# A change to a kernel

A Trainium2 kernel in raw Bass. Each change is traced through the code before it is run; then its result is given, and at the end why.

## The inputs

From the reference program:

~~~python
kernel_name = 'mk_adaln_d1_jaxref_r8_7c9596'
~~~

The reference program's inputs, by name, type and shape:

~~~text
L0_attn_x: float32 [4, 1024, 128]
L0_attn_W_q: float32 [128, 128]
L0_attn_W_k: float32 [128, 128]
L0_attn_W_v: float32 [128, 128]
L0_attn_W_o: float32 [128, 128]
L0_attn_gn_weight: float32 [128]
L0_attn_gn_bias: float32 [128]
L0_ffn_router_w: float32 [8, 128]
L0_ffn_router_b: float32 [8]
L0_ffn_w1: float32 [8, 512, 128]
L0_ffn_b1: float32 [8, 512]
L0_ffn_w2: float32 [8, 128, 512]
L0_ffn_b2: float32 [8, 128]
L0_ffn_ln_w: float32 [128]
L0_ffn_ln_b: float32 [128]
L0_c: float32 [4, 128]
L0_wmod: float32 [128, 768]
~~~

## The kernel

This version passes the check below. Parts that the changes do not touch are left out, as marked.

~~~python
from contextlib import ExitStack
import numpy as np
import concourse.bass as bass
from concourse import mybir
F32 = mybir.dt.float32
I32 = mybir.dt.int32
ACT = mybir.ActivationFunctionType
ALU = mybir.AluOpType
AX = mybir.AxisListType
P = 128
HEADS = 16
DH = P // HEADS
BATCHES = 4
SEQ = 1024
TILES = BATCHES * SEQ // P
TPB = SEQ // P
C = 64
CPT = P // C
GROUPS = 4
HPG = HEADS // GROUPS
EXPERTS = 8
FF = 512
FC = FF // P
TOKENS = TILES * P
TOP_K = 2
SLOTS = 256
NS = SLOTS // P
REGION = TOKENS + SLOTS
NOWHERE = 8 * TOKENS
ROW = P + 1
WIDE = 4
RING = 4
STEPS = -(-(TOP_K * TOKENS // SLOTS + EXPERTS - 1) // RING) * RING
EPS = 1e-5
EPS_FFN = 1e-12
def shape_constants():
    gamma = 1.0 - 2.0 ** (-5.0 - np.arange(HEADS, dtype=np.float64))
    head = np.arange(P) // DH
    j, i = np.arange(C)[:, None], np.arange(C)[None, :]
    decay = np.where(i >= j, gamma[:, None, None] ** np.maximum(i - j, 0), 0.0) / np.sqrt(DH)
    decay = np.tile(decay.transpose(1, 0, 2).reshape(C, HEADS * C), (CPT, 1))
    qdec = np.tile(gamma[head][:, None] ** (np.arange(C)[None, :] + 1) / np.sqrt(DH), (1, CPT))
    kdec = np.zeros((P, CPT, P))
    for c in range(CPT):
        kdec[c * C:(c + 1) * C, c] = gamma[head][None, :] ** (C - 1 - np.arange(C)[:, None])
    same = (head[:, None] == head[None, :]).astype(np.float64)
    n = np.arange(TILES * CPT)
    last = n % (TPB * CPT) == TPB * CPT - 1
    tables = {
        "ident": np.eye(P),
        "same_head": same,
        "head_mean": same / DH,
        "decay": decay,
        "qdec": qdec,
        "kdec": kdec.reshape(P, -1),
        "lane": (np.arange(P)[:, None] % 32 // DH == np.arange(HPG)[None, :]),
        "carry": np.where(last[None, :], 0.0, gamma[head][:, None] ** C),
        "keep": np.tile(1.0 - last[None, CPT - 1::CPT], (P, 1)),
        "before": (np.arange(P)[:, None] < np.arange(P)[None, :]),
        "ones": np.ones((P, P)),
        "region": np.tile(REGION * np.arange(EXPERTS)[None, :], (P, 1)),
        "token": np.arange(P)[:, None] + P * np.arange(TILES)[None, :],
        "rank": np.tile(np.arange(EXPERTS, 0, -1.0)[None, :], (P, 1)),
    }
    return {k: np.ascontiguousarray(v, np.float32) for k, v in tables.items()}
def plan_tables():
    e = np.arange(EXPERTS)
    tables = {
        "fill": np.tile(SLOTS * np.arange(TOKENS // SLOTS), EXPERTS),
        "upto": (e[None, :] <= e[:, None]).ravel(),
        "step": np.repeat(np.arange(STEPS), EXPERTS),
        "index": np.arange(STEPS),
        "start": REGION * e,
    }
    return {k: np.ascontiguousarray(v, np.float32) for k, v in tables.items()}
WEIGHTS = [("wqT", P), ("wkT", P), ("wvT", P), ("wkT2", P), ("woT", P), ("wmod", 6 * P), ("cT", BATCHES),
           ("gn_w", 1), ("gn_b", 1), ("rwT", EXPERTS), ("r_b", EXPERTS), ("ln_w", P), ("ln_b", P)]
EXPERT_COLS = FF + FC * P + FC + P
def offsets(widths):
    at, out = 0, {}
    for name, n in widths:
        out[name] = (at, at + n)
        at += n
    return out, at
def build(nc, x, weights, consts, experts, plan, out):
    const_at, const_cols = offsets([(k, v.shape[1]) for k, v in shape_constants().items()])
    weight_at, weight_cols = offsets(WEIGHTS)
    plan_at, plan_cols = offsets([(k, len(v)) for k, v in plan_tables().items()])
    dispatch = nc.dram_tensor("dispatch", (EXPERTS * REGION + SLOTS, ROW), F32).ap()
    returned = nc.dram_tensor("returned", (TOP_K * TOKENS, P), F32).ap()
    with ExitStack() as ctx:
        def sb(name, cols, parts=P, dtype=F32):
            return ctx.enter_context(nc.sbuf_tensor(name, [parts, cols], dtype))
        def sem(name):
            return ctx.enter_context(nc.semaphore(name))
        CONST = sb("CONST", const_cols)
        WGT = sb("WGT", weight_cols)
        def const(name):
            return CONST[:, const_at[name][0]:const_at[name][1]]
        def wgt(name):
            return WGT[:, weight_at[name][0]:weight_at[name][1]]
        X = sb("X", TILES * P)
        YT = sb("YT", TILES * P)
        ROWS = [sb(f"ROWS_{k}", TILES * ROW) for k in range(TOP_K)]
        CHOICE = sb("CHOICE", TOP_K * TILES)
# ... lines 106 to 116 left out
        MOD = sb("MOD", BATCHES * 4 * P)
        gate = sb("gate", 2 * BATCHES * P)
        WOG = sb("WOG", BATCHES * P)
        LNW, LNB = sb("LNW", BATCHES * P), sb("LNB", BATCHES * P)
# ... lines 121 to 124 left out
        hT = [sb(f"hT_{p}", P) for p in range(2)]
        qS = [sb(f"qS_{p}", P) for p in range(2)]
        Qm = [sb(f"Qm_{p}", HPG * P) for p in range(2)]
        KV = [sb(f"KV_{p}", 2 * P) for p in range(2)]
        Kd = [sb(f"Kd_{p}", CPT * P) for p in range(2)]
        Qd = [sb(f"Qd_{p}", P) for p in range(2)]
        PR = [sb(f"PR_{p}", HEADS * C) for p in range(2)]
        ySB = [sb(f"ySB_{p}", P) for p in range(2)]
        UM = sb("UM", CPT * P)
        STATE = [sb(f"STATE_{n}", P) for n in range(4)]
# ... lines 135 to 138 left out
        BE = TPB * EXPERTS
        route = sb("route", 4 * BE)
        CHOSEN = sb("CHOSEN", BE)
        CHOSEN_BEFORE = sb("CHOSEN_BEFORE", BE + EXPERTS)
        topv = sb("topv", 4 * TPB)
        slotf = sb("slotf", TOP_K * TPB)
        SLOT = sb("SLOT", TOP_K * TILES, dtype=I32)
        PLAN = sb("PLAN", plan_cols, 1)
        plan_w = sb("plan_w", 4 * EXPERTS + 2 * STEPS * EXPERTS + 4 * STEPS + EXPERTS * (TOKENS // SLOTS), 1)
        STEP_START = sb("STEP_START", STEPS, 1, I32)
        STEP_EXPERT = sb("STEP_EXPERT", STEPS, 1, I32)
        FILLED = sb("FILLED", EXPERTS, 1, I32)
        PADDING = sb("PADDING", NS * ROW)
        IN = [sb(f"IN_{r}", NS * ROW) for r in range(RING)]
        EW = [sb(f"EW_{r}", EXPERT_COLS) for r in range(RING)]
        DEST = [sb(f"DEST_{p}", NS, dtype=I32) for p in range(2)]
        INT = [sb(f"INT_{p}", SLOTS) for p in range(2)]
        HID = [sb(f"HID_{f}", SLOTS) for f in range(FC)]
        RES = [sb(f"RES_{p}", SLOTS) for p in range(2)]
        tick = sb("tick", 2)
        BACK = [sb(f"BACK_{p}", TOP_K * WIDE * P) for p in range(2)]
        fin = [sb(f"fin_{p}", WIDE * P) for p in range(2)]
        fstat = sb("fstat", TILES * 6)
        bank = [ctx.enter_context(nc.psum_tensor(f"bank{n}", [P, 512], F32)) for n in range(8)]
        TB, QB, KB, YB = bank[0], bank[1], bank[2], bank[3]
        SC = bank[4:8]
        x_loaded = [sem(f"x_loaded{b}") for b in range(BATCHES)]
        const_loaded, wgt_loaded = sem("const_loaded"), sem("wgt_loaded")
        dve_chain, act_step, pool_step, silu_ready = sem("dve_chain"), sem("act_step"), sem("pool_step"), sem("silu_ready")
# ... lines 168 to 170 left out
        h0_ready, h0T_ready, hT_ready = sem("h0_ready"), sem("h0T_ready"), sem("hT_ready")
        q_ready, kv_ready, qm_ready = sem("q_ready"), sem("kv_ready"), sem("qm_ready")
        kvs_ready, qd_ready = sem("kvs_ready"), sem("qd_ready")
        sc_ready, p_ready = sem("sc_ready"), sem("p_ready")
        u_ready, um_ready, s_ready = sem("u_ready"), sem("um_ready"), sem("s_ready")
        y_ready, ysb_ready, yT_ready, YT_ready = sem("y_ready"), sem("ysb_ready"), sem("yT_ready"), sem("YT_ready")
# ... lines 177 to 196 left out
        def need(eng, s, value):
            if isinstance(value, int) and value <= 0:
                return
            eng.wait_ge(s, value)
        def tile_loop(eng, step):
            step(0, 0)
            step(1, 1)
            with eng.Fori(1, TILES // 2 - 1) as pair:
                step(2 * pair, 0)
                step(2 * pair + 1, 1)
            step(TILES - 2, 0)
            step(TILES - 1, 1)
        def group_loop(eng, step):
            step(0, 0)
            step(1, 1)
            with eng.Fori(1, TILES // WIDE // 2 - 1) as pair:
                step(2 * pair, 0)
                step(2 * pair + 1, 1)
            step(TILES // WIDE - 2, 0)
            step(TILES // WIDE - 1, 1)
        def expert_loop(eng, step):
            for r in range(RING):
                step(r, r)
            with eng.Fori(1, STEPS // RING - 1) as turn:
                for r in range(RING):
                    step(RING * turn + r, r)
            for r in range(RING):
                step(STEPS - RING + r, r)
        def cols(tensor, t, n=P):
            return tensor[:, t * n:(t + 1) * n] if isinstance(t, int) else tensor[:, bass.ds(t * n, n)]
        def last_tile(t):
            return isinstance(t, int) and t == TILES - 1
        def first_tile(t):
            return isinstance(t, int) and t == 0
        @block.sync
        def _(sp):
            x_v = x.rearrange("b (n p) d -> p b n d", p=P)
            for b in range(BATCHES):
                sp.dma_start(X[:, b * SEQ:(b + 1) * SEQ].rearrange("p (n d) -> p n d", d=P), x_v[:, b])\
                  .then_inc(x_loaded[b], 16)
                if b == 0:
                    sp.dma_start(WGT[:, :], weights).then_inc(wgt_loaded, 16)
                    sp.dma_start(CONST[:, :], consts).then_inc(const_loaded, 16)
            sp.dma_start(PLAN[:, :], plan).then_inc(plan_loaded, 16)
            sp.wait_ge(plan_ready, 3)
            for e in range(EXPERTS):
                end = sp.value_load(FILLED[0:1, e:e + 1], min_val=e * REGION, max_val=e * REGION + TOKENS)
                sp.dma_start(dispatch[bass.ds(end, SLOTS), :].rearrange("(n p) d -> p n d", p=P),
                             PADDING[:, :].rearrange("p (n d) -> p n d", d=ROW)).then_inc(padded, 16)
            sp.dma_start(dispatch[EXPERTS * REGION:, :].rearrange("(n p) d -> p n d", p=P),
                         PADDING[:, :].rearrange("p (n d) -> p n d", d=ROW)).then_inc(padded, 16)
            sp.wait_ge(padded, 16 * (EXPERTS + 1))
            def load_weights(i, r):
                need(sp, res_ready, i - RING + 1)
                e = sp.value_load(cols(STEP_EXPERT, i, 1), min_val=0, max_val=EXPERTS - 1)
                sp.dma_start(EW[r][:, :], experts[bass.ds(e, 1)].rearrange("a p n -> p (a n)")).then_inc(ew_loaded[r], 16)
            def load_rows(i, r):
                start = sp.value_load(cols(STEP_START, i, 1), min_val=0, max_val=EXPERTS * REGION)
                sp.dma_start(IN[r][:, :].rearrange("p (n d) -> p n d", d=ROW),
                             dispatch[bass.ds(start, SLOTS), :].rearrange("(n p) d -> p n d", p=P))\
                  .then_inc(in_loaded[r], 16)
            def load_step(i, r):
                if not (isinstance(i, int) and i < RING):
                    load_weights(i, r)
                load_rows(i, r)
            for r in range(RING):
                load_weights(r, r)
            sp.wait_ge(scattered, 16 * TOP_K * TILES)
            expert_loop(sp, load_step)
            for p in range(2):
                sp.wait_ge(sent_back[p], 16 * NS * STEPS // 2)
            back_v = returned.rearrange("(k g n p) d -> g p k n d", k=TOP_K, n=WIDE, p=P)
            out_v = out.rearrange("b (g n p) d -> (b g) p n d", n=WIDE, p=P)
            def at_group(view, g):
                return view[g] if isinstance(g, int) else view[bass.ds(g, 1)]
            def load_back(g, p):
                need(sp, sum_b, WIDE * (g - 1))
                dst = BACK[p][:, :].rearrange("p (k n d) -> p k n d", k=TOP_K, d=P)
                for k in range(TOP_K):
                    src = back_v[g][:, k] if isinstance(g, int) else \
                        back_v[bass.ds(g, 1), :, k].rearrange("g p n d -> p (g n) d")
                    sp.dma_start(dst[:, k], src).then_inc(back_loaded[p], 16)
            def store(g, p):
                need(sp, fin_ready, g + 1)
                dst = out_v[g] if isinstance(g, int) else out_v[bass.ds(g, 1)].rearrange("g p n d -> p (g n) d")
                sp.dma_start(dst, fin[p][:, :].rearrange("p (n d) -> p n d", d=P)).then_inc(stored[p], 16)
            group_loop(sp, load_back)
            group_loop(sp, store)
            for p in range(2):
                sp.wait_ge(stored[p], 16 * TILES // WIDE // 2)
        @block.gpsimd
        def _(pool):
            nc.gpsimd.memset(minus_half[:, :], -0.5).then_inc(pool_step, 1)
            nc.gpsimd.memset(STATE[0][:, :], 0.0).then_inc(pool_step, 1)
            nc.gpsimd.memset(CHOSEN_BEFORE[:, :], 0.0).then_inc(pool_step, 1)
            nc.gpsimd.memset(tick[:, :], 0.0).then_inc(pool_step, 1)
            nc.gpsimd.memset(PADDING[:, :], 0.0).then_inc(pool_step, 1)
            pool.wait_ge(pool_step, 5)
            pad = PADDING[:, :].rearrange("p (n d) -> p n d", d=ROW)
            nc.gpsimd.memset(pad[:, :, P:ROW], float(NOWHERE)).then_inc(pool_step, 1)
            step = [0]
            def rsqrt(dst, src):
                step[0] += 1
                pool.wait_ge(var_ready, step[0])
                n = dst.shape[1]
                nc.gpsimd.tensor_tensor(dst, src, minus_half[:, 0:n], ALU.pow).then_inc(rstd_ready, 1)
            for b in range(BATCHES):
                rsqrt(rstd1[:, b * TPB:(b + 1) * TPB], var[:, b * TPB:(b + 1) * TPB])
            rsqrt(gsc[:, 0:BATCHES], gsc[:, BATCHES:2 * BATCHES])
            for b in range(BATCHES):
                at = slice(b * TPB, (b + 1) * TPB)
                rsqrt(rstd2[:, at], var[:, at])
            for b in range(BATCHES):
                pool.wait_ge(slot_ready, b + 1)
                pool.wait_ge(row_ready, 2 * TOP_K * (b + 1))
                for n in range(TPB):
                    t = b * TPB + n
                    for k in range(TOP_K):
                        at = (b * TOP_K + k) * TPB + n
                        nc.gpsimd.indirect_dma_start(
                            dispatch, bass.IndirectOffsetOnAxis(SLOT[:, at:at + 1], 0),
                            ROWS[k][:, t * ROW:(t + 1) * ROW], None).then_inc(scattered, 16)
            def send_back(i, r):
                p = r % 2
                need(pool, tick_done, i)
                need(pool, res_ready, i + 1)
                nc.gpsimd.tensor_tensor(tick[:, 0:1], tick[:, 1:2], tick[:, 1:2], ALU.add).then_inc(tick_done, 1)
                for n in range(NS):
                    nc.gpsimd.indirect_dma_start(
                        returned, bass.IndirectOffsetOnAxis(DEST[p][:, n:n + 1], 0),
                        RES[p][:, n * P:(n + 1) * P], None,
                        bounds_check=TOP_K * TOKENS - 1, oob_is_err=False).then_inc(sent_back[p], 16)
            expert_loop(pool, send_back)
            rsqrt(rstd1[:, :], var[:, :])
        @block.scalar
        def _(act):
            act.wait_ge(wgt_loaded, 16)
            nc.scalar.activation(silu[:, 0:BATCHES], wgt("cT"), ACT.Exp, scale=-1.0).then_inc(act_step, 1)
            def front(u, p):
                need(act, h0T_ready, u + 1)
                need(act, kv_ready, u - 1)
                nc.scalar.activation(hT[p][:, :], TB[:, 0:P], ACT.Identity, bias=cols(shiftT, u, 1),
                                     scale=cols(scaleT, u, 1)).then_inc(hT_ready, 1)
            def queries(u, p):
                need(act, q_ready, u + 1)
                need(act, qd_ready, u - 1)
                nc.scalar.activation(qS[p][:, :], QB[:, 0:P], ACT.Copy)
                need(act, sc_ready, 4 * (u - 1))
                for a in range(HPG):
                    dst = Qm[p][:, :].rearrange("q (c a i) -> q c a i", c=CPT, a=HPG)[:, :, a, :]
                    last = nc.scalar.activation(dst, QB[:, 0:P].rearrange("q (c i) -> q c i", c=CPT), ACT.Copy,
                                                scale=const("lane")[:, a:a + 1])
                last.then_inc(qm_ready, 1)
            def y_back(t):
                need(act, yT_ready, t + 1)
                nc.scalar.activation(cols(YT, t), TB[:, 0:P], ACT.Copy).then_inc(YT_ready, 1)
            def step(t, p):
                if not last_tile(t):
                    front(t + 1, 1 - p)
                if not first_tile(t):
                    y_back(t - 1)
                if not last_tile(t):
                    queries(t + 1, 1 - p)
            act.wait_ge(const_loaded, 16)
            act.wait_ge(mod_read, 2)
            front(0, 0)
            queries(0, 0)
            tile_loop(act, step)
            y_back(TILES - 1)
            act.wait_ge(gn_ready, 1)
            act.wait_ge(YT_ready, TILES)
            def norm_y(g, p):
                need(act, att_ready, g - 1)
                for n in range(WIDE):
                    t = g * WIDE + n
                    last = nc.scalar.activation(yn[p][:, n * P:(n + 1) * P], cols(YT, t), ACT.Identity,
                                                bias=cols(gb_t, t, 1), scale=cols(ga_t, t, 1))
                last.then_inc(yn_ready, 1)
            group_loop(act, norm_y)
            for b in range(BATCHES):
                for p in range(2):
                    g = 2 * b + p
                    act.wait_ge(h2T_ready, g + 1)
                    need(act, lg_ready, g - 1)
                    nc.scalar.activation(h2t[p][:, :], bank[2 + p][:, :], ACT.Copy).then_inc(h2t_ready, 1)
                    for k in range(TOP_K):
                        dst = ROWS[k][:, g * WIDE * ROW:(g + 1) * WIDE * ROW].rearrange("p (n d) -> p n d", d=ROW)
                        nc.scalar.activation(dst[:, :, 0:P], h2[p][:, :].rearrange("p (n d) -> p n d", d=P), ACT.Copy)\
                            .then_inc(row_ready, 1)
                act.wait_ge(exp_in, b + 1)
                nc.scalar.activation(topv[:, 3 * TPB:4 * TPB], topv[:, 2 * TPB:3 * TPB], ACT.Exp).then_inc(exp_out, 1)
            def gelu(i, r):
                for f in range(FC):
                    need(act, hid_ps, i * FC + f + 1)
                    if f == 0:
                        need(act, moe_ready, i)
                    nc.scalar.activation(HID[f][:, :], bank[f][:, 0:SLOTS], ACT.Gelu,
                                         bias=EW[r][:, FF + FC * P + f:FF + FC * P + f + 1]).then_inc(hid_ready, 1)
            expert_loop(act, gelu)
            act.wait_ge(last_ready, 1)
            def normalise_sum(g, p):
                need(act, fin_ready, g - 1)
                need(act, stored[p], (g - p) * 8)
                for n in range(WIDE):
                    t = g * WIDE + n
                    at = t * ROW
                    src = ROWS[0][:, at:at + P] if isinstance(t, int) else ROWS[0][:, bass.ds(at, P)]
                    last = nc.scalar.activation(fin[p][:, n * P:(n + 1) * P], src, ACT.Identity,
                                                bias=cols(mean1, t, 1), scale=cols(rstd1, t, 1))
                last.then_inc(fin_a, 1)
            group_loop(act, normalise_sum)
        @block.tensor
        def _(pe):
# ... lines 410 to 416 left out
            for b in range(BATCHES):
                mm(bank[b][:, :], cols(silu_bc, b), wgt("wmod")[:, 2 * P:6 * P],
                   start=True, stop=True).then_inc(mod_ready, 1)
            def transpose_in(u, p):
                need(pe, h0_ready, u + 1)
                need(pe, YT_ready, u - 2)
                if isinstance(u, int) and u == 1:
                    pe.wait_ge(hT_ready, 1)
                nc.tensor.transpose(TB[:, 0:P], h0[p][:, :], const("ident")).then_inc(h0T_ready, 1)
            def project(u, p):
                need(pe, hT_ready, u + 1)
                need(pe, qm_ready, u)
                mm(QB[:, 0:P], wgt("wqT"), hT[p][:, :], start=True, stop=True).then_inc(q_ready, 1)
                need(pe, kvs_ready, u)
                mm(KB[:, 0:P], wgt("wkT"), hT[p][:, :], start=True, stop=True)
                mm(KB[:, P:3 * P], hT[p][:, :], WGT[:, weight_at["wvT"][0]:weight_at["wkT2"][1]],
                   start=True, stop=True, skip_group_check=True).then_inc(kv_ready, 1)
            def scores(t, p):
                need(pe, qm_ready, t + 1)
                need(pe, kvs_ready, t + 1)
                for g in range(GROUPS):
                    need(pe, p_ready, GROUPS * (t - 1) + g + 1)
                    rows = slice(32 * g, 32 * g + 32)
                    for c in range(CPT):
                        last = mm(SC[g][c * C:(c + 1) * C, 0:HPG * C], KV[p][rows, c * C:(c + 1) * C],
                                  Qm[p][rows, c * HPG * C:(c + 1) * HPG * C], start=True, stop=True)
                    last.then_inc(sc_ready, 1)
            def y_transpose(t, p):
                need(pe, ysb_ready, t + 1)
                need(pe, hT_ready, min(t + 3, TILES) if isinstance(t, int) else t + 3)
                nc.tensor.transpose(TB[:, 0:P], ySB[p][:, :], const("ident")).then_inc(yT_ready, 1)
            def state_updates(t, p):
                need(pe, ysb_ready, t)
                for c in range(CPT):
                    last = mm(YB[:, (1 + c) * P:(2 + c) * P], Kd[p][:, c * P:(c + 1) * P], KV[p][:, P:2 * P],
                              start=True, stop=True, skip_group_check=True)
                last.then_inc(u_ready, 1)
            def outputs(t, p):
                need(pe, um_ready, 2 * t + 2)
                need(pe, qd_ready, t + 1)
                need(pe, p_ready, GROUPS * (t + 1))
                need(pe, s_ready, 2 * t + 1)
                for c in range(CPT):
                    mm(YB[c * C:(c + 1) * C, 0:P], Qd[p][:, c * C:(c + 1) * C], STATE[(2 * p + c) % 4][:, :],
                       start=True, stop=False, skip_group_check=True)
                for h in range(HEADS):
                    for c in range(CPT):
                        rows = slice(c * C, (c + 1) * C)
                        last = mm(YB[rows, h * DH:(h + 1) * DH], PR[p][rows, h * C:(h + 1) * C],
                                  KV[p][rows, P + h * DH:P + (h + 1) * DH], start=False, stop=True,
                                  skip_group_check=True)
                last.then_inc(y_ready, 1)
            def step(t, p):
                if not last_tile(t):
                    transpose_in(t + 1, 1 - p)
                scores(t, p)
                if not first_tile(t):
                    y_transpose(t - 1, 1 - p)
                if not last_tile(t):
                    project(t + 1, 1 - p)
                state_updates(t, p)
                outputs(t, p)
            pe.wait_ge(const_loaded, 16)
            pe.wait_ge(mod_read, 2 + BATCHES)
            transpose_in(0, 0)
            project(0, 0)
            pe.wait_ge(pool_step, 6)
            tile_loop(pe, step)
            y_transpose(TILES - 1, 1)
            pe.wait_ge(gmean_ready, 1)
            mm(bank[4][:, 0:2 * BATCHES], const("head_mean"), gn[:, :], start=True, stop=True).then_inc(gmean_ready, 1)
            def attend(g, p):
                need(pe, yn_ready, g + 1)
                need(pe, x2_ready, g - 1)
                b = g // 2
                for n in range(WIDE):
                    last = mm(bank[p][:, n * P:(n + 1) * P], yn[p][:, n * P:(n + 1) * P], cols(WOG, b), start=True,
                              stop=True, skip_group_check=True)
                last.then_inc(att_ready, 1)
# ... lines 496 to 504 left out
                        last = nc.tensor.transpose(bank[2 + p][:, at], h2[p][:, at], const("ident"))
# ... lines 506 to 523 left out
            def transpose_rows(r):
                for n in range(NS):
                    last = nc.tensor.transpose(bank[4 + r % 2][:, n * P:(n + 1) * P], IN[r][:, n * ROW:n * ROW + P],
                                               const("ident"))
                last.then_inc(inT_ps, 1)
            def expert_step(i, r):
                p = r % 2
                for f in range(FC):
                    if f == 0:
                        need(pe, inT_ready, i + 1)
                    need(pe, hid_ready, (i - 1) * FC + f + 1)
                    mm(bank[f][:, 0:SLOTS], EW[r][:, f * P:(f + 1) * P], INT[p][:, :], start=True, stop=True)\
                        .then_inc(hid_ps, 1)
# ... lines 537 to 547 left out
            def loaded(s, r, turn):
                pe.wait_ge(s[r], 16 * (turn + 1))
            def ring_round(turn, last):
                for r in range(RING):
                    i = RING * turn + r
                    loaded(ew_loaded, r, turn)
                    expert_step(i, r)
                    if not (last and r == RING - 1):
                        rn = (r + 1) % RING
                        loaded(in_loaded, rn, turn + (r == RING - 1))
                        transpose_rows(rn)
                    second_layer(i, r)
# ... lines 560 to 566 left out
        def _(dve):
            v = nc.vector
            chain = [0]
            def link(ins):
                chain[0] += 1
                ins.then_inc(dve_chain, 1)
                dve.wait_ge(dve_chain, chain[0])
            def moments(stats, mean, variance, tmp, eps):
                s = stats.rearrange("p (t s) -> p t s", s=6)
                link(v.tensor_tensor(tmp, s[:, :, 1], s[:, :, 4], ALU.subtract))
                link(v.tensor_tensor(mean, s[:, :, 1], s[:, :, 4], ALU.add))
                link(v.tensor_scalar(mean, mean, 0.5, None, ALU.mult))
                link(v.tensor_tensor(tmp, tmp, tmp, ALU.mult))
                link(v.tensor_tensor(variance, s[:, :, 2], s[:, :, 5], ALU.add))
                link(v.tensor_scalar(variance, variance, 1.0 / P, eps, ALU.mult, ALU.add))
                v.scalar_tensor_tensor(out=variance, in0=tmp, scalar=0.25, in1=variance, op0=ALU.mult,
                                       op1=ALU.add).then_inc(var_ready, 1)
            def per_batch(ap):
                return ap.unsqueeze(2).broadcast_to((P, BATCHES, TPB))
# ... lines 586 to 611 left out
            def clamp_gate(k):
                g = mod[:, :, k, :]
                hi = gate[:, BATCHES * P:].rearrange("p (b d) -> p b d", b=BATCHES)
                link(v.scalar_tensor_tensor(out=hi, in0=g, scalar=-1.0, in1=g, op0=ALU.mult, op1=ALU.max))
                link(v.tensor_scalar(hi, hi, 0.25, None, ALU.max))
                link(v.tensor_scalar(three(gate), g, 0.0, 2.0, ALU.is_ge, ALU.mult))
                link(v.scalar_tensor_tensor(out=gate[:, 0:BATCHES * P], in0=gate[:, 0:BATCHES * P], scalar=-1.0,
                                            in1=gate[:, BATCHES * P:], op0=ALU.add, op1=ALU.mult))
# ... lines 620 to 624 left out
            link(v.tensor_scalar(mod[:, :, 2, :], mod[:, :, 2, :], 1.0, None, ALU.add))
            def normalise(u, p):
                need(dve, h0T_ready, u - 1)
                v.tensor_scalar(h0[p][:, :], cols(X, u), cols(mean1, u, 1), cols(rstd1, u, 1), ALU.subtract,
                                ALU.mult).then_inc(h0_ready, 1)
            def keys_values(u, p):
                need(dve, y_ready, u - 1)
                need(dve, kv_ready, u + 1)
                v.tensor_copy(KV[p][:, :], KB[:, 0:2 * P])
                v.tensor_tensor(Kd[p][:, :].rearrange("q (c d) -> q c d", c=CPT),
                                KB[:, 2 * P:3 * P].unsqueeze(1).broadcast_to((P, CPT, P)),
                                const("kdec").rearrange("q (c d) -> q c d", c=CPT), ALU.mult).then_inc(kvs_ready, 1)
                need(dve, qm_ready, u + 1)
                v.tensor_tensor(Qd[p][:, :], qS[p][:, :], const("qdec"), ALU.mult).then_inc(qd_ready, 1)
            def mask(t, p):
                for g in range(GROUPS):
                    need(dve, sc_ready, GROUPS * t + g + 1)
                    at = slice(g * HPG * C, (g + 1) * HPG * C)
                    v.tensor_tensor(PR[p][:, at], SC[g][:, 0:HPG * C], const("decay")[:, at], ALU.mult)\
                     .then_inc(p_ready, 1)
            def y_out(t, p):
                need(dve, yT_ready, t - 1)
                need(dve, y_ready, t + 1)
                v.tensor_copy(ySB[p][:, :], YB[:, 0:P]).then_inc(ysb_ready, 1)
            def states(t, p):
                need(dve, u_ready, t + 1)
                v.tensor_tensor(UM[:, 0:P], YB[:, P:2 * P], const("same_head"), ALU.mult).then_inc(um_ready, 1)
                v.scalar_tensor_tensor(out=UM[:, P:2 * P], in0=YB[:, 2 * P:3 * P], scalar=cols(const("keep"), t, 1),
                                       in1=const("same_head"), op0=ALU.mult, op1=ALU.mult).then_inc(um_ready, 1)
                for c in range(CPT):
                    if c == 0:
                        need(dve, um_ready, 2 * t + 2)
                    else:
                        need(dve, s_ready, 2 * t + 1)
                    v.scalar_tensor_tensor(out=STATE[(2 * p + c + 1) % 4][:, :], in0=STATE[(2 * p + c) % 4][:, :],
                                           scalar=cols(const("carry"), 2 * t + c, 1), in1=UM[:, c * P:(c + 1) * P],
                                           op0=ALU.mult, op1=ALU.add).then_inc(s_ready, 1)
            def y_stats(t):
                v.bn_stats(cols(ystat, t, 6), cols(YT, t)).then_inc(ystat_ready, 1)
            def step(t, p):
                if not last_tile(t):
                    normalise(t + 1, 1 - p)
                if not first_tile(t):
                    y_out(t - 1, 1 - p)
                mask(t, p)
                if not first_tile(t):
                    need(dve, YT_ready, t)
                if not last_tile(t):
                    keys_values(t + 1, 1 - p)
                if not first_tile(t):
                    y_stats(t - 1)
                need(dve, s_ready, 2 * t)
                states(t, p)
            dve.wait_ge(rstd_ready, BATCHES)
            dve.wait_ge(pool_step, 6)
            normalise(0, 0)
            keys_values(0, 0)
            tile_loop(dve, step)
            y_out(TILES - 1, 1)
            dve.wait_ge(YT_ready, TILES)
            y_stats(TILES - 1)
            dve.wait_ge(ystat_ready, TILES)
# ... lines 687 to 751 left out
            def first_of_largest(logits, value, onehot):
                link(v.tensor_reduce(value, logits, AX.X, ALU.max))
                link(v.tensor_tensor(onehot, logits, wide(value), ALU.is_equal))
                link(v.tensor_tensor(onehot, onehot, over(const("rank")), ALU.mult))
                link(v.tensor_reduce(per_tile(2), onehot, AX.X, ALU.max))
                link(v.tensor_tensor(onehot, over(const("rank")), wide(per_tile(2)), ALU.is_equal))
# ... lines 758 to 809 left out
            FS = TOKENS // SLOTS
# ... lines 811 to 838 left out
            def take_rows(r):
                p = r % 2
                v.tensor_copy(INT[p][:, :], bank[4 + p][:, 0:SLOTS]).then_inc(inT_ready, 1)
# ... lines 842 to 851 left out
            def c_step(i, r):
                if not (isinstance(i, int) and i == STEPS - 1):
                    need(dve, inT_ps, i + 2)
                    need(dve, hid_ps, FC * i)
                    take_rows((r + 1) % RING)
                take_dest(i, r)
# ... lines 858 to 860 left out
            def row(t):
                at = t * ROW
                return ROWS[0][:, at:at + P] if isinstance(t, int) else ROWS[0][:, bass.ds(at, P)]
# ... lines 864 to 877 left out
            def sums_stats(g):
                for n in range(WIDE):
                    t = g * WIDE + n
                    v.bn_stats(cols(fstat, t, 6), row(t)).then_inc(fstat_ready, 1)
# ... lines 882 to 889 left out
            def finish(g, p):
                b = g // 2
                need(dve, fin_a, g + 1)
                v.tensor_tensor(four(fin[p][:, :]), four(fin[p][:, :]), all4(cols(LNW, b)), ALU.mult).then_inc(fin_b, 1)
                need(dve, fin_b, g + 1)
                y = YT[:, g * WIDE * P:(g + 1) * WIDE * P] if isinstance(g, int) else \
                    YT[:, bass.ds(g * (WIDE * P), WIDE * P)]
                v.tensor_tensor(fin[p][:, :], fin[p][:, :], y, ALU.add).then_inc(fin_ready, 1)
            group_loop(dve, finish)
def kernel(**inputs):
    import concourse.bacc as _bacc
    from concourse.bass_utils import run_bass_kernel_spmd as _run
    def arr(name):
        return np.ascontiguousarray(inputs[name])
    def rows(name):
        return np.tile(arr(name)[None, :], (P, 1))
# ... lines 906 to 927 left out
    args = [nc.dram_tensor(k, a.shape, mybir.dt.from_np(a.dtype), kind="ExternalInput").ap() for k, a in arrays.items()]
    args.append(nc.dram_tensor("out", arrays["x"].shape, F32, kind="ExternalOutput").ap())
# ... lines 930 to 932 left out
~~~

## The check

Each version is built for the chip and then run in the instruction-level simulator with its race detector on. The run must end, and the outputs must be finite and agree with the reference within bounds. A version can fail by a data race, a semaphore race, a deadlock, NaN or inf, wrong values, a read of memory that it has not written, or a refusal by the build. The simulator fills memory that was never written with NaN and refuses most reads of bytes that still belong to an earlier tile.

## Change 1, to the kernel above

~~~diff
--- before.py
+++ after.py
@@ -14,10 +14,9 @@
 SEQ = 1024
 TILES = BATCHES * SEQ // P
 TPB = SEQ // P
-C = 64
-CPT = P // C
 GROUPS = 4
 HPG = HEADS // GROUPS
+LANE = 32 + DH
 EXPERTS = 8
 FF = 512
 FC = FF // P
@@ -36,26 +35,20 @@
 def shape_constants():
     gamma = 1.0 - 2.0 ** (-5.0 - np.arange(HEADS, dtype=np.float64))
     head = np.arange(P) // DH
-    j, i = np.arange(C)[:, None], np.arange(C)[None, :]
+    j, i = np.arange(P)[:, None], np.arange(P)[None, :]
     decay = np.where(i >= j, gamma[:, None, None] ** np.maximum(i - j, 0), 0.0) / np.sqrt(DH)
-    decay = np.tile(decay.transpose(1, 0, 2).reshape(C, HEADS * C), (CPT, 1))
-    qdec = np.tile(gamma[head][:, None] ** (np.arange(C)[None, :] + 1) / np.sqrt(DH), (1, CPT))
-    kdec = np.zeros((P, CPT, P))
-    for c in range(CPT):
-        kdec[c * C:(c + 1) * C, c] = gamma[head][None, :] ** (C - 1 - np.arange(C)[:, None])
-    same = (head[:, None] == head[None, :]).astype(np.float64)
-    n = np.arange(TILES * CPT)
-    last = n % (TPB * CPT) == TPB * CPT - 1
+    decay = decay.transpose(1, 0, 2).reshape(P, HEADS * P)
+    last = np.arange(TILES) % TPB == TPB - 1
     tables = {
         "ident": np.eye(P),
-        "same_head": same,
-        "head_mean": same / DH,
+        "same_head": (head[:, None] == head[None, :]),
+        "head_mean": (head[:, None] == head[None, :]) / DH,
         "decay": decay,
-        "qdec": qdec,
-        "kdec": kdec.reshape(P, -1),
-        "lane": (np.arange(P)[:, None] % 32 // DH == np.arange(HPG)[None, :]),
-        "carry": np.where(last[None, :], 0.0, gamma[head][:, None] ** C),
-        "keep": np.tile(1.0 - last[None, CPT - 1::CPT], (P, 1)),
+        "qdec": gamma[head][:, None] ** (i + 1) / np.sqrt(DH),
+        "kdec": gamma[head][None, :] ** (P - 1 - j),
+        "of_head": (head[:, None] == np.arange(HEADS)[None, :]),
+        "carry": np.where(last[None, :], 0.0, gamma[head][:, None] ** P),
+        "keep": np.tile(1.0 - last[None, :], (P, 1)),
         "before": (np.arange(P)[:, None] < np.arange(P)[None, :]),
         "ones": np.ones((P, P)),
         "region": np.tile(REGION * np.arange(EXPERTS)[None, :], (P, 1)),
@@ -123,15 +116,14 @@
         ga_t, gb_t = sb("gn_scale", TILES), sb("gn_shift", TILES)
         h0 = [sb(f"h0_{p}", P) for p in range(2)]
         hT = [sb(f"hT_{p}", P) for p in range(2)]
-        qS = [sb(f"qS_{p}", P) for p in range(2)]
-        Qm = [sb(f"Qm_{p}", HPG * P) for p in range(2)]
-        KV = [sb(f"KV_{p}", 2 * P) for p in range(2)]
-        Kd = [sb(f"Kd_{p}", CPT * P) for p in range(2)]
+        QK = [sb(f"QK_{p}", 2 * P) for p in range(2)]
+        Qm = [sb(f"Qm_{p}", HEADS * P) for p in range(2)]
         Qd = [sb(f"Qd_{p}", P) for p in range(2)]
-        PR = [sb(f"PR_{p}", HEADS * C) for p in range(2)]
-        ySB = [sb(f"ySB_{p}", P) for p in range(2)]
-        UM = sb("UM", CPT * P)
-        STATE = [sb(f"STATE_{n}", P) for n in range(4)]
+        V = [sb(f"V_{p}", GROUPS * HPG * LANE) for p in range(2)]
+        Kd = [sb(f"Kd_{p}", P) for p in range(2)]
+        PR = [sb(f"PR_{p}", HEADS * P) for p in range(2)]
+        UM = sb("UM", P)
+        STATE = [sb(f"STATE_{p}", P) for p in range(2)]
         yn = [sb(f"yn_{g}", WIDE * P) for g in range(2)]
         hn = [sb(f"hn_{g}", WIDE * P) for g in range(2)]
         h2 = [sb(f"h2_{g}", WIDE * P) for g in range(2)]
@@ -156,8 +148,8 @@
         HID = [sb(f"HID_{f}", SLOTS) for f in range(FC)]
         RES = [sb(f"RES_{p}", SLOTS) for p in range(2)]
         tick = sb("tick", 2)
-        BACK = [sb(f"BACK_{p}", TOP_K * WIDE * P) for p in range(2)]
-        fin = [sb(f"fin_{p}", WIDE * P) for p in range(2)]
+        BACK = [PR[p][:, 0:TOP_K * WIDE * P] for p in range(2)]
+        fin = [Qm[p][:, 0:WIDE * P] for p in range(2)]
         fstat = sb("fstat", TILES * 6)
         bank = [ctx.enter_context(nc.psum_tensor(f"bank{n}", [P, 512], F32)) for n in range(8)]
         TB, QB, KB, YB = bank[0], bank[1], bank[2], bank[3]
@@ -169,11 +161,11 @@
         var_ready, rstd_ready = sem("var_ready"), sem("rstd_ready")
         mod_ready, mod_read = sem("mod_ready"), sem("mod_read")
         h0_ready, h0T_ready, hT_ready = sem("h0_ready"), sem("h0T_ready"), sem("hT_ready")
-        q_ready, kv_ready, qm_ready = sem("q_ready"), sem("kv_ready"), sem("qm_ready")
+        qk_ps, qk_ready, kv_ready, qm_ready = sem("qk_ps"), sem("qk_ready"), sem("kv_ready"), sem("qm_ready")
         kvs_ready, qd_ready = sem("kvs_ready"), sem("qd_ready")
         sc_ready, p_ready = sem("sc_ready"), sem("p_ready")
         u_ready, um_ready, s_ready = sem("u_ready"), sem("um_ready"), sem("s_ready")
-        y_ready, ysb_ready, yT_ready, YT_ready = sem("y_ready"), sem("ysb_ready"), sem("yT_ready"), sem("YT_ready")
+        y_ready, YT_ready = sem("y_ready"), sem("YT_ready")
         ystat_ready = sem("ystat_ready")
         gmean_ready, gn_ready = sem("gmean_ready"), sem("gn_ready")
         yn_ready, att_ready, x2_ready = sem("yn_ready"), sem("att_ready"), sem("x2_ready")
@@ -226,8 +218,8 @@
             return tensor[:, t * n:(t + 1) * n] if isinstance(t, int) else tensor[:, bass.ds(t * n, n)]
         def last_tile(t):
             return isinstance(t, int) and t == TILES - 1
-        def first_tile(t):
-            return isinstance(t, int) and t == 0
+        def near_end(t):
+            return isinstance(t, int) and t >= TILES - 2
         @block.sync
         def _(sp):
             x_v = x.rearrange("b (n p) d -> p b n d", p=P)
@@ -292,6 +284,8 @@
             nc.gpsimd.memset(tick[:, :], 0.0).then_inc(pool_step, 1)
             nc.gpsimd.memset(PADDING[:, :], 0.0).then_inc(pool_step, 1)
             pool.wait_ge(pool_step, 5)
+            for p in range(2):
+                nc.gpsimd.memset(V[p][:, :], 0.0).then_inc(pool_step, 1)
             pad = PADDING[:, :].rearrange("p (n d) -> p n d", d=ROW)
             nc.gpsimd.memset(pad[:, :, P:ROW], float(NOWHERE)).then_inc(pool_step, 1)
             step = [0]
@@ -302,6 +296,21 @@
                 nc.gpsimd.tensor_tensor(dst, src, minus_half[:, 0:n], ALU.pow).then_inc(rstd_ready, 1)
             for b in range(BATCHES):
                 rsqrt(rstd1[:, b * TPB:(b + 1) * TPB], var[:, b * TPB:(b + 1) * TPB])
+            def queries(u, p):
+                need(pool, qk_ready, u + 1)
+                need(pool, sc_ready, GROUPS * (u - 1))
+                nc.gpsimd.tensor_tensor(Qm[p][:, :].rearrange("p (h i) -> p h i", i=P),
+                                        QK[p][:, 0:P].unsqueeze(1).broadcast_to((P, HEADS, P)),
+                                        const("of_head").unsqueeze(2).broadcast_to((P, HEADS, P)),
+                                        ALU.mult).then_inc(qm_ready, 1)
+                need(pool, y_ready, u - 1)
+                nc.gpsimd.tensor_tensor(Qd[p][:, :], QK[p][:, 0:P], const("qdec"), ALU.mult).then_inc(qd_ready, 1)
+            def a_step(t, p):
+                if not last_tile(t):
+                    queries(t + 1, 1 - p)
+            pool.wait_ge(const_loaded, 16)
+            queries(0, 0)
+            tile_loop(pool, a_step)
             rsqrt(gsc[:, 0:BATCHES], gsc[:, BATCHES:2 * BATCHES])
             for b in range(BATCHES):
                 at = slice(b * TPB, (b + 1) * TPB)
@@ -337,32 +346,26 @@
                 need(act, kv_ready, u - 1)
                 nc.scalar.activation(hT[p][:, :], TB[:, 0:P], ACT.Identity, bias=cols(shiftT, u, 1),
                                      scale=cols(scaleT, u, 1)).then_inc(hT_ready, 1)
-            def queries(u, p):
-                need(act, q_ready, u + 1)
+            def queries_keys(u, p):
+                need(act, qk_ps, u + 1)
+                need(act, sc_ready, GROUPS * (u - 1))
                 need(act, qd_ready, u - 1)
-                nc.scalar.activation(qS[p][:, :], QB[:, 0:P], ACT.Copy)
-                need(act, sc_ready, 4 * (u - 1))
-                for a in range(HPG):
-                    dst = Qm[p][:, :].rearrange("q (c a i) -> q c a i", c=CPT, a=HPG)[:, :, a, :]
-                    last = nc.scalar.activation(dst, QB[:, 0:P].rearrange("q (c i) -> q c i", c=CPT), ACT.Copy,
-                                                scale=const("lane")[:, a:a + 1])
-                last.then_inc(qm_ready, 1)
+                nc.scalar.activation(QK[p][:, :], QB[:, 0:2 * P], ACT.Copy).then_inc(qk_ready, 1)
             def y_back(t):
-                need(act, yT_ready, t + 1)
-                nc.scalar.activation(cols(YT, t), TB[:, 0:P], ACT.Copy).then_inc(YT_ready, 1)
+                need(act, y_ready, t + 1)
+                nc.scalar.activation(cols(YT, t), YB[:, 0:P], ACT.Copy).then_inc(YT_ready, 1)
             def step(t, p):
                 if not last_tile(t):
-                    front(t + 1, 1 - p)
-                if not first_tile(t):
-                    y_back(t - 1)
-                if not last_tile(t):
-                    queries(t + 1, 1 - p)
+                    queries_keys(t + 1, 1 - p)
+                if not near_end(t):
+                    front(t + 2, p)
+                y_back(t)
             act.wait_ge(const_loaded, 16)
             act.wait_ge(mod_read, 2)
             front(0, 0)
-            queries(0, 0)
+            front(1, 1)
+            queries_keys(0, 0)
             tile_loop(act, step)
-            y_back(TILES - 1)
             act.wait_ge(gn_ready, 1)
             act.wait_ge(YT_ready, TILES)
             def norm_y(g, p):
@@ -419,70 +422,56 @@
                    start=True, stop=True).then_inc(mod_ready, 1)
             def transpose_in(u, p):
                 need(pe, h0_ready, u + 1)
-                need(pe, YT_ready, u - 2)
-                if isinstance(u, int) and u == 1:
-                    pe.wait_ge(hT_ready, 1)
+                need(pe, hT_ready, u)
                 nc.tensor.transpose(TB[:, 0:P], h0[p][:, :], const("ident")).then_inc(h0T_ready, 1)
             def project(u, p):
                 need(pe, hT_ready, u + 1)
-                need(pe, qm_ready, u)
-                mm(QB[:, 0:P], wgt("wqT"), hT[p][:, :], start=True, stop=True).then_inc(q_ready, 1)
+                need(pe, qk_ready, u)
+                mm(QB[:, 0:P], wgt("wqT"), hT[p][:, :], start=True, stop=True)
+                mm(QB[:, P:2 * P], wgt("wkT"), hT[p][:, :], start=True, stop=True, skip_group_check=True)\
+                    .then_inc(qk_ps, 1)
                 need(pe, kvs_ready, u)
-                mm(KB[:, 0:P], wgt("wkT"), hT[p][:, :], start=True, stop=True)
-                mm(KB[:, P:3 * P], hT[p][:, :], WGT[:, weight_at["wvT"][0]:weight_at["wkT2"][1]],
+                need(pe, um_ready, u - 1)
+                mm(KB[:, 0:2 * P], hT[p][:, :], WGT[:, weight_at["wvT"][0]:weight_at["wkT2"][1]],
                    start=True, stop=True, skip_group_check=True).then_inc(kv_ready, 1)
             def scores(t, p):
                 need(pe, qm_ready, t + 1)
-                need(pe, kvs_ready, t + 1)
                 for g in range(GROUPS):
                     need(pe, p_ready, GROUPS * (t - 1) + g + 1)
-                    rows = slice(32 * g, 32 * g + 32)
-                    for c in range(CPT):
-                        last = mm(SC[g][c * C:(c + 1) * C, 0:HPG * C], KV[p][rows, c * C:(c + 1) * C],
-                                  Qm[p][rows, c * HPG * C:(c + 1) * HPG * C], start=True, stop=True)
-                    last.then_inc(sc_ready, 1)
-            def y_transpose(t, p):
-                need(pe, ysb_ready, t + 1)
-                need(pe, hT_ready, min(t + 3, TILES) if isinstance(t, int) else t + 3)
-                nc.tensor.transpose(TB[:, 0:P], ySB[p][:, :], const("ident")).then_inc(yT_ready, 1)
-            def state_updates(t, p):
-                need(pe, ysb_ready, t)
-                for c in range(CPT):
-                    last = mm(YB[:, (1 + c) * P:(2 + c) * P], Kd[p][:, c * P:(c + 1) * P], KV[p][:, P:2 * P],
-                              start=True, stop=True, skip_group_check=True)
-                last.then_inc(u_ready, 1)
+                    mm(SC[g][:, :], QK[p][:, P:2 * P], Qm[p][:, g * HPG * P:(g + 1) * HPG * P], start=True,
+                       stop=True).then_inc(sc_ready, 1)
+            def state_update(t, p):
+                need(pe, kvs_ready, min(t + 2, TILES) if isinstance(t, int) else t + 2)
+                values = V[p][:, :].rearrange("p (h c) -> p h c", c=LANE)[:, :, 0:DH]
+                mm(KB[:, 2 * P:3 * P], Kd[p][:, :], values, start=True, stop=True, skip_group_check=True)\
+                    .then_inc(u_ready, 1)
             def outputs(t, p):
-                need(pe, um_ready, 2 * t + 2)
+                need(pe, YT_ready, t)
                 need(pe, qd_ready, t + 1)
+                need(pe, s_ready, t)
+                mm(YB[:, 0:P], STATE[p][:, :], Qd[p][:, :], start=True, stop=False, skip_group_check=True)
                 need(pe, p_ready, GROUPS * (t + 1))
-                need(pe, s_ready, 2 * t + 1)
-                for c in range(CPT):
-                    mm(YB[c * C:(c + 1) * C, 0:P], Qd[p][:, c * C:(c + 1) * C], STATE[(2 * p + c) % 4][:, :],
-                       start=True, stop=False, skip_group_check=True)
-                for h in range(HEADS):
-                    for c in range(CPT):
-                        rows = slice(c * C, (c + 1) * C)
-                        last = mm(YB[rows, h * DH:(h + 1) * DH], PR[p][rows, h * C:(h + 1) * C],
-                                  KV[p][rows, P + h * DH:P + (h + 1) * DH], start=False, stop=True,
-                                  skip_group_check=True)
+                for a in range(HPG):
+                    for g in range(GROUPS):
+                        at, h = g * HPG * LANE + 32 * a, g * HPG + a
+                        last = mm(YB[32 * g:32 * (g + 1), 0:P], V[p][:, at:at + 32], PR[p][:, h * P:(h + 1) * P],
+                                  start=False, stop=(a == HPG - 1), skip_group_check=True)
                 last.then_inc(y_ready, 1)
             def step(t, p):
                 if not last_tile(t):
-                    transpose_in(t + 1, 1 - p)
+                    project(t + 1, 1 - p)
                 scores(t, p)
-                if not first_tile(t):
-                    y_transpose(t - 1, 1 - p)
-                if not last_tile(t):
-                    project(t + 1, 1 - p)
-                state_updates(t, p)
+                if not near_end(t):
+                    transpose_in(t + 2, p)
+                state_update(t, p)
                 outputs(t, p)
             pe.wait_ge(const_loaded, 16)
             pe.wait_ge(mod_read, 2 + BATCHES)
             transpose_in(0, 0)
+            transpose_in(1, 1)
             project(0, 0)
-            pe.wait_ge(pool_step, 6)
+            pe.wait_ge(pool_step, 8)
             tile_loop(pe, step)
-            y_transpose(TILES - 1, 1)
             pe.wait_ge(gmean_ready, 1)
             mm(bank[4][:, 0:2 * BATCHES], const("head_mean"), gn[:, :], start=True, stop=True).then_inc(gmean_ready, 1)
             def attend(g, p):
@@ -630,57 +619,43 @@
             def keys_values(u, p):
                 need(dve, y_ready, u - 1)
                 need(dve, kv_ready, u + 1)
-                v.tensor_copy(KV[p][:, :], KB[:, 0:2 * P])
-                v.tensor_tensor(Kd[p][:, :].rearrange("q (c d) -> q c d", c=CPT),
-                                KB[:, 2 * P:3 * P].unsqueeze(1).broadcast_to((P, CPT, P)),
-                                const("kdec").rearrange("q (c d) -> q c d", c=CPT), ALU.mult).then_inc(kvs_ready, 1)
-                need(dve, qm_ready, u + 1)
-                v.tensor_tensor(Qd[p][:, :], qS[p][:, :], const("qdec"), ALU.mult).then_inc(qd_ready, 1)
+                v.tensor_copy(V[p][:, :].rearrange("p (h c) -> p h c", c=LANE)[:, :, 0:DH],
+                              KB[:, 0:P].rearrange("p (h d) -> p h d", d=DH))
+                v.tensor_tensor(Kd[p][:, :], KB[:, P:2 * P], const("kdec"), ALU.mult).then_inc(kvs_ready, 1)
             def mask(t, p):
                 for g in range(GROUPS):
                     need(dve, sc_ready, GROUPS * t + g + 1)
-                    at = slice(g * HPG * C, (g + 1) * HPG * C)
-                    v.tensor_tensor(PR[p][:, at], SC[g][:, 0:HPG * C], const("decay")[:, at], ALU.mult)\
-                     .then_inc(p_ready, 1)
-            def y_out(t, p):
-                need(dve, yT_ready, t - 1)
-                need(dve, y_ready, t + 1)
-                v.tensor_copy(ySB[p][:, :], YB[:, 0:P]).then_inc(ysb_ready, 1)
-            def states(t, p):
+                    if g == 0:
+                        need(dve, y_ready, t - 1)
+                    at = slice(g * HPG * P, (g + 1) * HPG * P)
+                    v.tensor_tensor(PR[p][:, at], SC[g][:, :], const("decay")[:, at], ALU.mult).then_inc(p_ready, 1)
+            def state(t, p):
                 need(dve, u_ready, t + 1)
-                v.tensor_tensor(UM[:, 0:P], YB[:, P:2 * P], const("same_head"), ALU.mult).then_inc(um_ready, 1)
-                v.scalar_tensor_tensor(out=UM[:, P:2 * P], in0=YB[:, 2 * P:3 * P], scalar=cols(const("keep"), t, 1),
+                need(dve, s_ready, t)
+                v.scalar_tensor_tensor(out=UM[:, :], in0=KB[:, 2 * P:3 * P], scalar=cols(const("keep"), t, 1),
                                        in1=const("same_head"), op0=ALU.mult, op1=ALU.mult).then_inc(um_ready, 1)
-                for c in range(CPT):
-                    if c == 0:
-                        need(dve, um_ready, 2 * t + 2)
-                    else:
-                        need(dve, s_ready, 2 * t + 1)
-                    v.scalar_tensor_tensor(out=STATE[(2 * p + c + 1) % 4][:, :], in0=STATE[(2 * p + c) % 4][:, :],
-                                           scalar=cols(const("carry"), 2 * t + c, 1), in1=UM[:, c * P:(c + 1) * P],
-                                           op0=ALU.mult, op1=ALU.add).then_inc(s_ready, 1)
+                need(dve, um_ready, t + 1)
+                need(dve, y_ready, t)
+                v.scalar_tensor_tensor(out=STATE[1 - p][:, :], in0=STATE[p][:, :], scalar=cols(const("carry"), t, 1),
+                                       in1=UM[:, :], op0=ALU.mult, op1=ALU.add).then_inc(s_ready, 1)
             def y_stats(t):
                 v.bn_stats(cols(ystat, t, 6), cols(YT, t)).then_inc(ystat_ready, 1)
             def step(t, p):
                 if not last_tile(t):
-                    normalise(t + 1, 1 - p)
-                if not first_tile(t):
-                    y_out(t - 1, 1 - p)
+                    keys_values(t + 1, 1 - p)
+                if not near_end(t):
+                    normalise(t + 2, p)
+                need(dve, YT_ready, t)
                 mask(t, p)
-                if not first_tile(t):
-                    need(dve, YT_ready, t)
-                if not last_tile(t):
-                    keys_values(t + 1, 1 - p)
-                if not first_tile(t):
+                if not (isinstance(t, int) and t == 0):
                     y_stats(t - 1)
-                need(dve, s_ready, 2 * t)
-                states(t, p)
+                state(t, p)
             dve.wait_ge(rstd_ready, BATCHES)
-            dve.wait_ge(pool_step, 6)
+            dve.wait_ge(pool_step, 8)
             normalise(0, 0)
+            normalise(1, 1)
             keys_values(0, 0)
             tile_loop(dve, step)
-            y_out(TILES - 1, 1)
             dve.wait_ge(YT_ready, TILES)
             y_stats(TILES - 1)
             dve.wait_ge(ystat_ready, TILES)
~~~

### Trace

1. The diff in order.
 - Constants: `C`, `CPT` go, `LANE = 40` comes. `decay` becomes 2048 columns, `kdec` and `qdec` 128, `of_head` 16, `carry` and `keep` 32.
 - Buffers: `qS`, `KV`, `ySB` go. `QK`, `V` come, `Qm` and `PR` become 2048 columns each, `STATE` two slots, `BACK` and `fin` views of `PR` and `Qm`.
 - Semaphores: `qk_ps`, `qk_ready` replace `q_ready`; `ysb_ready`, `yT_ready` go.
 - Pool: `V` memsets, and `queries` writing `Qm`, `Qd`.
 - ACT: `queries_keys` reads QB, `front` runs two tiles ahead, `y_back` reads YB.
 - PE: one chunk of 128; `state_update` writes KB columns 256 to 383; outputs go transposed into YB.
 - DVE: `keys_values`, `mask`, `state`, and a new step order.

2. Do the tables describe a chunk of 128? `decay.transpose(1, 0, 2)` gives [j, h, i], which matches `PR` column h*128+i. `qdec` is gamma^(i+1)/sqrt(DH) by channel and token, `kdec` is gamma^(127-j) by token and channel, `carry` is gamma^128. For t=7 `carry` and `keep` are both 0, so the state entering batch 1 is zero. The recurrence is right.

3. Does the lane trick place heads correctly? Head h=4g+a starts at column 160g+40a. The slice `at = g*160 + 32*a`, 32 wide, covers local columns 32a to 32a+31. For a=0 to 3 the head sits at 0, 40, 80, 120, hence offset 8a in slices 0-31, 32-63, 64-95, 96-127. The neighbours fall outside each slice. Output row 32g+8a+d is channel 8h+d, and the other rows receive zeros.

4. Who writes those zeros? `memset(V[p])` brings `pool_step` from 5 to 7, and the pad memset to 8. DVE executes `wait_ge(pool_step, 8)` before its first copy into V, and PE waits for 8 before `tile_loop`. The removed value 6 would have been too low; both visible waits were raised. No unwritten column is read.

5. YB accumulation. The `STATE` matmul has start=True over 128 partitions, columns 0 to 127; the sixteen 32-row matmuls have start=False. By the Trainium skill's PSUM page a start clears the bank over the quadrants written, then sets bits in its columns, so later ones add. No other matmul in the tile loop writes YB now, so no open group is cleared. The 32-row outputs start at 0, 32, 64, 96, the legal column tiles. `STATE^T Qd` is value channel by token, the layout `YT` needs.

6. KB is shared by `project` and `state_update`. Can PE write while DVE reads? `project(t+1)` waits `kvs_ready` t+1 and `um_ready` t, so the reads of `keys_values(t)` and of `state(t-1)` ended. `state_update(t)` waits `kvs_ready` t+2, so the read of tile t+1's keys and values ended. For t=0: 2; t=15: 17; t=31: min gives 32. Nothing else writes KB before DVE's `state(t)` raises `um_ready`. The collision is closed.

7. The other banks. TB: `transpose_in(u)` waits `hT_ready` u, so `front(u-1)` has read. QB: `project(u)` waits `qk_ready` u. SC[g]: `p_ready` 4(t-1)+g+1. YB: `outputs(t)` waits `YT_ready` t, and ACT alone reads it, after `y_ready` t+1. Each bank has one reader at a time. The second start=True in QB clears bits only, not data, and nothing there accumulates.

8. SBUF reuse by two slots.
 - `QK[p]`: ACT waits `sc_ready` 4(u-1) and `qd_ready` u-1, covering PE and Pool readers of u-2.
 - `Qm`: Pool waits `sc_ready` 4(u-1). `Qd`: `y_ready` u-1.
 - `V`, `Kd`: `y_ready` u-1 covers outputs and the earlier state update, since matmuls complete in order. `PR`: `y_ready` t-1.
 - `h0`: `h0T_ready` u-1. `hT`: `kv_ready` u-1, incremented after all projections.
 - `STATE[1-p]`: `y_ready` t means `outputs(t-1)` has read it. `UM`: `s_ready` t.
 Does PE see ACT's `QK` write before scores? `qm_ready` t+1 follows Pool's `qk_ready` wait, so yes.

9. Deadlock, first trips. ACT `front(0)`, `front(1)` release both transposes and `project(0)`; `queries_keys(0)`, `queries(0)` and `keys_values(0)` follow. PE step 0: `project(1)` needs hT 2, qk 1, kvs 1. `transpose_in(2)` needs h0 3, from DVE after `keys_values(1)`, which needs only kv 2. `state_update(0)` needs kvs 2, `outputs(0)` needs p 4. Step 1: `project(2)` needs hT 3 and um 1; `state(0)` needs u 1 and y 0. `keys_values(2)` needs y 1, already given by `outputs(0)`. DVE `mask(1)` needs YT 1, from `y_back(0)`.

10. Middle and end. At t=15 Pool's `Qd` for 16 needs y 15 from `outputs(14)`, already issued; `scores(15)` needs qm 16, issued in Pool's step 14 before the `Qd` wait of that step. ACT `front(17)` needs h0T 18, from PE before `outputs(15)`, and that transpose needs h0 18 from DVE before `mask(15)`. No cycle. The loop runs t=2 to 29, and its `front(31)` lies in t=29; steps 30 and 31 skip by `near_end`.

11. Aliases. `fin` is written by ACT after `last_ready`, far behind the attention's scores. `BACK` is loaded after `sent_back`, reached through routing and experts that depend on all YT. Every element of the views is written by DMA or ACT first. The views are slices and accept the `[:, :]` indexing printed.

12. Operand legality. Pool's `queries` takes SBUF only: `QK`, `CONST`, `Qm`, `Qd`. DVE operations have one PSUM input. `state_update` moves a 128 by 16 by 8 pattern with step 40 into 128 PSUM columns: counts agree at 128, and the order is channel order. The mm helper lies in left-out lines, so whether a 3-D operand against a 2-D output satisfies it is not shown; the Trainium skill does not say.

13. Space. Columns in printed names: the group through LNB 25,878; attention buffers with `ga_t`, `gb_t` 11,456; `yn`, `hn`, `h2` plus an equal `h2t` 4,096; routing and plan 2,112; PADDING, IN, EW 5,914; DEST through `fstat` 2,246. Total 51,702, or 206,808 bytes. Against about 208 KiB, about 6,000 bytes remain for unprinted small tables. The exact total cannot be formed; a 512-column `silu_bc` (width assumed) and two 192-column statistics still leave about 2.4 KB. Without the aliases 12,288 bytes more would have overflowed.

14. Statistics. `y_stats(t-1)` follows `need(dve, YT_ready, t)`, and the final one waits `YT_ready` TILES. The removed `ySB` waits had no other printed reader.

15. Weighing. No race, cycle or wrong value follows from the printed lines. The riskiest access is the KB third quarter, closed by `need(pe, kvs_ready, min(t + 2, TILES)...)` and `need(pe, um_ready, u - 1)`. What remains open is build acceptance: the 3-D moving operand and tight space. The forecast is a pass.

Verdict before the run: it passes the check (chance of passing: 77 in 100).

### Result

The version failed with a data race.

~~~text
PsumBankConflict: PSUM bank conflict (core 0): PE WRITE(bank2) and the earlier DVE READ(bank2) both use PSUM bank 2, partitions 0-31, and nothing orders them: the earlier instruction is DVE instruction #393 and engine PE is only synchronized with DVE instructions through #391.
Prior Instruction I-2914 : DVE TensorScalarPtr wait:S[s_ready]>=30 out=[dt.float32@UM_set:[[128, 128], [1, 128]]] in=[dt.float32@bank2_set+256:[[512, 128], [1, 128]], dt.float32@CONST_set+2766:[[3072, 128], [1, 1]], dt.float32@CONST_set+128:[[3072, 128], [1, 128]]] op0=AluOpType.mult reverse0=False op1=AluOpType.mult reverse1=False apply_transpose=False is_tensor_scalar_addr=False is_scalar_tensor_tensor=True is_tensor_tensor_scan=False negate_second_output=False  update:S[um_ready]++1
Current Instruction I-1948 :  PE Matmult wait:S[kvs_ready]>=32 out=[dt.float32@bank2_set+256:[[512, 128], [1, 128]]] in=[dt.float32@V_1_set:[[640, 128], [40, 16], [1, 8]], dt.float32@Kd_1_set:[[128, 128], [1, 128]]] start_tensor_calc=True stop_tensor_calc=True tile_size=(128, 128) tile_position=(0, 0)  update:S[u_ready]++1
~~~

## Trying a fix

PE's write with `kvs_ready>=32` into bank2+256 (`KB` columns 256 to 383) is `state_update(31)`. The DVE read waiting `s_ready>=30` is `state(30)`. For t up to 30, `kvs_ready` t+2 comes from `keys_values(t+1)` in DVE step t, behind `state(t-1)`. At t=31 the change's `min(t + 2, TILES)` gives 32, raised by `keys_values(31)` in step 30, before `state(30)`. The `um_ready` wait in `project` would order the read, but the last step skips `project`. PE's sync through #391 fits `scores(31)` waiting on `mask(30)`; `y_stats(29)` and the read, #393, follow. Step 6 missed this order. The repair can supply `um_ready` 31; `state_update` itself is the place, since it runs on every tile. No other printed end guard loses a wait this way.

~~~diff
--- before.py
+++ after.py
@@ -443,4 +443,5 @@
             def state_update(t, p):
                 need(pe, kvs_ready, min(t + 2, TILES) if isinstance(t, int) else t + 2)
+                need(pe, um_ready, t)
                 values = V[p][:, :].rearrange("p (h c) -> p h c", c=LANE)[:, :, 0:DH]
                 mm(KB[:, 2 * P:3 * P], Kd[p][:, :], values, start=True, stop=True, skip_group_check=True)\
~~~

`um_ready` reaches t when `state(t-1)` has read `KB`, so tile 31 is ordered as well. That read needs `u_ready` t from the preceding `state_update`, and `um_ready` rises before the wait on `y_ready`, so no cycle forms. Earlier tiles already had this order. No memory is added. The run built and reached the last tile; what remains is a fault after the loop, in the views `BACK` and `fin`, or in the values. Chance of passing: 88 in 100.

The patched version passed the check.

The run confirms that with `need(pe, um_ready, t)` no conflict remains and the outputs agree with the reference; the patched version was not run on a chip. The patch cures the fault. Up to t=30 its wait repeats an order already held; only tile 31 gains one. A wait under `last_tile(t)` in PE's `step`, ahead of `state_update`, would also do.

## Why change 1 failed

By the Trainium skill's PSUM page, two engines in one bank and quadrant must be ordered. Before the change, `need(pe, um_ready, 2 * t + 2)` in `outputs` and `need(pe, ysb_ready, t)` in `state_updates` ordered these reads on every tile. On a chip, an overlap would raise `PSUM_COLLISION` and corrupt data; whether timing brings it about was not run.

The trace in hindsight. Step 6 ran the numbers to t=31 for `kvs_ready` alone and took for granted a `project` before every `state_update`. The guard `if not last_tile(t)` on the first lines of PE's `step` shows otherwise. Step 15 then named this access as the riskiest and held it closed by the `kvs_ready` wait and by `need(pe, um_ready, u - 1)` in `project`; its statement that no race follows from the printed lines is false.

Step 14 asked only about the removed `ySB` waits as such, and concluded that they had no other printed reader. The removed `need(pe, ysb_ready, t)` had also ordered the reads of `states(t - 1)`, because DVE runs `y_out(t - 1)` after it. The trace never mentions that the `um_ready` wait left `outputs`.

Step 9 misstates the start, without effect on the failure: `transpose_in(0)` comes before `front(0)`, and `front(1)` waits for `transpose_in(1)`, so the two do not release both transposes. Step 7's list of the other banks holds. The operand question left open in step 12 is answered: the version was built and its matmul appears in the message. The space question of step 13 is settled by the same build.

To carry over. When a wait that guards a shared region sits in a different function from the access it protects, run each trip on which a guard applies, here the last, and check that the function holding the wait is still called or that another wait gives the order. For a removed wait, list every access it ordered, not only those to the buffer it is named after.
